# A change to a kernel

A Trainium2 kernel in raw Bass. Each change is traced through the code before it is run; then its result is given, and at the end why.

## The inputs

From the reference program:

~~~python
kernel_name = 'mk_recurrent_d1_jaxref_r8_fd75f4'
~~~

The reference program's inputs, by name, type and shape:

~~~text
L0_attn_hidden: float32 [2, 1024, 128]
L0_attn_norm1_w: float32 [128]
L0_attn_norm2_w: float32 [128]
L0_attn_g_wq: float32 [128, 128]
L0_attn_g_kv_down: float32 [128, 32]
L0_attn_g_k_up: float32 [32, 32]
L0_attn_g_v_up: float32 [32, 32]
L0_attn_g_wo: float32 [128, 128]
L0_attn_l_wq: float32 [128, 128]
L0_attn_l_wk: float32 [128, 32]
L0_attn_l_wv: float32 [128, 32]
L0_attn_l_wo: float32 [128, 128]
L0_ffn_router_weight: float32 [8, 128]
L0_ffn_router_bias: float32 [8]
L0_ffn_gate_up_proj: float32 [8, 512, 128]
L0_ffn_gate_up_proj_bias: float32 [8, 512]
L0_ffn_down_proj: float32 [8, 128, 256]
L0_ffn_down_proj_bias: float32 [8, 128]
~~~

## The kernel

This version passes the check below. Parts that the changes do not touch are left out, as marked.

~~~python
import concourse.bass as bass
from concourse import mybir
from contextlib import ExitStack
B, S, D = 2, 1024, 128
T = S // 128
H, KVH, HD = 16, 4, 8
J = H // KVH
WIN = 32
E, I = 8, 256
TOPK = 4
LIMIT, ALPHA = 7.0, 1.702
LN_EPS, RMS_EPS = 1e-5, 1e-6
HEADS = H + KVH
QK = HEADS * HD
PROJ = QK + KVH * HD
PARTS = 4
QKSCALE = 64.0
EXP_SCALE = 1.0 / (QKSCALE * QKSCALE * HD ** 0.5)
MAGIC = float(0x5F3759DF)
CH = 512
NCH = S // CH
IT = I // 128
WSCALE = 32.0
ACC = WSCALE * WSCALE
HU = NCH * E * IT
UNITS = [(b, t, kt) for b in range(B) for t in range(T) for kt in [t] + list(range(t))]
NU, NG = len(UNITS), len(UNITS) // B
ENDS = {u: UNITS[u][0] * T + UNITS[u][1] for u in range(NU) if u + 1 == NU or UNITS[u + 1][:2] != UNITS[u][:2]}
TURNS = {}
for end, tile in sorted(ENDS.items()):
    TURNS[max([end + 2] + [step + 2 for step in TURNS])] = tile
STAGES = [(b, ph) for ph in ("g", "l") for b in range(B)]
HT = T // 2
HH = HT * HEADS
LJ = 5 * T - 1
NQ, NR, NL = 11, 5, 5
NW = (4 * E + 2 * E) // 4
NGUW = E
def local_job(t, k):
    return 5 * t + k - (1 if t > 0 else 0)
def schedule():
    def spread(main, side):
        out, at = [], 0
        for i, m in enumerate(main):
            to = (i + 1) * len(side) // len(main)
            out += [m] + side[at:to]
            at = to
        return out
    def Q(qh, ks=range(NQ)):
        return [("Q", qh, k) for k in ks]
    def R(b):
        return [("R", b, k) for k in range(NR)]
    def G(lo, hi):
        return [("G", u) for u in range(lo, hi)]
    def result(b):
        return [("O", b * NCH + c) for c in range(NCH)]
    steps = []
    weights = [("W", n) for n in range(NW + 1)]
    steps += Q(0, range(3)) + spread(Q(0, range(3, NQ)), weights)
    steps += Q(1, range(2))
    def side(qh, gap, after):
        return [Q(qh, [k]) for k in range(2, 6)] + [gap[:1], Q(qh, [6, 7]) + gap[1:2], gap[2:], after][-4 if qh > 1 else -3:] \
            + [Q(qh, [k]) for k in (8, 9, 10)]
    between = [[] for _ in range(NU + 1)]
    def place(at, groups):
        for i, group in enumerate(groups):
            between[at + i] += group
    place(0, side(1, [], Q(2, [0, 1])))
    place(11, side(2, R(0)[:3], Q(3, [0, 1])))
    place(22, side(3, [], []))
    place(33, [R(0)[3:4], R(0)[4:]] + [Q(4, [0, 1])])
    place(NG + 2, side(4, R(1)[:3], Q(5, [0, 1])))
    place(NG + 14, side(5, [], []))
    place(NG + 26, [R(1)[3:4], R(1)[4:]])
    for u in range(-1, NU):
        steps += [("G", u)] + between[u + 1]
    fills = []
# ... lines 78 to 83 left out
    first = spread(sum(local[:T], []), Q(6) + Q(7))
# ... lines 85 to 88 left out
def gated_attention_moe_kernel(nc, hidden, n1, n2, g_wq, g_kvd, g_ku, g_vu, g_wo, l_wq, l_wk, l_wv, l_wo,
                               r_w, r_b, gu_w, gu_b, dn_w, dn_b, c32, c16, out):
    fp32, fp16, i32 = mybir.dt.float32, mybir.dt.float16, mybir.dt.int32
    ALU = mybir.AluOpType
    ACT = mybir.ActivationFunctionType
    AXX = mybir.AxisListType.X
    SCHEDULE = schedule()
    ctx = ExitStack()
    with ctx:
        def sb(name, shape, dt=fp32):
            return ctx.enter_context(nc.sbuf_tensor(name, shape, dt))
        def sem(name):
            return ctx.enter_context(nc.semaphore(name))
# ... lines 102 to 104 left out
        rope = {"g": k32[:, 192:320], "l": k32[:, 320:448]}
# ... lines 106 to 125 left out
        xT = sb("xT", [128, HT * 128])
        xh = sb("xh", [128, B, S], fp16)
        xl = sb("xl", [128, B, S], fp16)
        stats = sb("stats", [128, HT, 6])
        mv = sb("mv", [128, HT, 2])
        rs = sb("rs", [128, 4, HT])
        ntmp = sb("ntmp", [128, 2, HH])
        qk = sb("qk", [128, HH, HD])
        rot = sb("rot", [128, HH, HD])
        rtmp = sb("rtmp", [128, HH, HD])
        sq = sb("sq", [128, HH, HD])
        msq = sb("msq", [128, HH])
        rn = sb("rn", [128, HH])
# ... lines 139 to 142 left out
        P = sb("P", [128, 3, KVH * 512])
# ... lines 144 to 151 left out
        rank = sb("rank", [128, T * E])
# ... lines 153 to 165 left out
        ps = ctx.enter_context(nc.psum_tensor("ps", [128, 4096], fp32))
        def bank(i, n=1):
            return ps[:, i * 512:(i + n) * 512]
        PAIR = [bank(0, 2), bank(4, 2)]
        OB = [bank(2), bank(6)]
        M = bank(3)
        SIDE = bank(7)
        LS, LO = bank(0), bank(2)
        RING = [bank(4), bank(5), bank(6)]
        Y = bank(7)
        def q_banks(qh):
            if qh == 0:
                return [bank(0), bank(1), bank(2), bank(3), bank(0), bank(1), bank(2)]
            return [SIDE if qh < 6 else bank(1)] * 7
        w_dram = nc.dram_tensor("combine_rows", [B, E, S], fp32, kind="Internal").ap()
# ... lines 181 to 203 left out
        s_kTs = sem("kT_written")
        s_qt = sem("q_transposed")
        s_qTs = sem("qT_written")
# ... lines 207 to 249 left out
            def load_x(b, h):
                sp.dma_start(xs[:, b, h * HT:(h + 1) * HT, :],
                             hidden[b, h * HT * 128:(h + 1) * HT * 128, :].rearrange("(t p) d -> p t d", p=128)).then_inc(s_x[2 * b + h], 16)
# ... lines 253 to 288 left out
        def _(pe):
# ... lines 290 to 310 left out
            def qkv(qh, k):
                q, h = divmod(qh, 2)
                b, ph = STAGES[q]
                XT, PR0, PR1, LG, KT, QT0, QT1 = q_banks(qh)
                if k == 2:
                    if ph == "g":
                        pe.wait_ge(s_xn, qh + 1)
                    else:
                        pe.wait_ge(s_x1, b * T + (h + 1) * HT)
                    if qh > 0:
                        pe.wait_ge(s_qTs, 2 * qh)
                    if qh == 1:
                        pe.wait_ge(s_pe_, 6)
                    if qh == 4:
                        pe.wait_ge(s_wts, 2)
                    if qh == 6:
                        pe.wait_ge(s_ex, 2 * NU)
                    for i in range(HT):
                        last = nc.tensor.transpose(XT[:, i * 128:(i + 1) * 128], x[:, b, h * HT + i, :], ident)
                    last.then_inc(s_xtp, 1)
                if k == 3 or k == 4:
                    i = k - 3
                    if k == 3:
                        pe.wait_ge(s_xts, qh + 1)
                        if qh == 0:
                            pe.wait_ge(s_pe_, 4)
                        if qh == 4:
                            pe.wait_ge(s_pe_, 7)
                    else:
                        pe.wait_ge(s_pev, 2 * qh + 1)
                    for j in range(2):
                        last = nc.tensor.matmul((PR0, PR1)[i][:, j * PROJ:(j + 1) * PROJ], xT[:, (2 * i + j) * 128:(2 * i + j + 1) * 128],
                                                wproj[ph][:, :], start=True, stop=True)
                    last.then_inc(s_prj, 1)
                if k == 5 and ph == "g":
                    pe.wait_ge(s_pev, 2 * qh + 2)
                    for i in range(HT):
                        last = nc.tensor.matmul(LG[:, i * E:(i + 1) * E], xT[:, i * 128:(i + 1) * 128], rwT[:, :],
                                                start=True, stop=True)
                    last.then_inc(s_lg, 1)
                def turn(dst, t, head):
                    return nc.tensor.transpose(dst, stk[:, t * HEADS + head:t * HEADS + head + KVH, :, :].rearrange("p a b d -> p (a b d)"),
                                               k16[:, :])
                if k == 8:
                    pe.wait_ge(s_stk, qh + 1)
                    if qh == 0:
                        pe.wait_ge(s_att, 7 * 16)
                    for t in range(HT):
                        last = turn(KT.bitcast(fp16)[:, t * 128:(t + 1) * 128], t, H)
                    last.then_inc(s_kt, 1)
                if k == 9 or k == 10:
                    i = k - 9
                    if qh > 0:
                        pe.wait_ge(*((s_kTs, qh + 1) if i == 0 else (s_qTs, 2 * qh + 1)))
                    for a in range(2):
                        for j in range(J):
                            at = a * 512 + j * 128
                            last = turn((QT0, QT1)[i].bitcast(fp16)[:, at:at + 128], 2 * i + a, j * KVH)
                    last.then_inc(s_qt, 1)
            def router(b, k):
                if k >= 3:
                    i = k - 3
                    if i == 0:
                        pe.wait_ge(s_cw, b + 1)
                        pe.wait_ge(s_qTs, 8 + 4 * b)
                    else:
                        pe.wait_ge(s_wts, 2 * b + 1)
                    for j in range(HT):
                        last = nc.tensor.transpose(SIDE[0:E, j * 128:(j + 1) * 128], cw[:, i * HT + j, :], ident)
                    last.then_inc(s_wtp, 1)
            def scores(u, part):
                b, t, kt = UNITS[u]
                if kt == t and t in (0, HT) and part == 0:
                    pe.wait_ge(s_kTs, 2 * b + 1 + t // HT)
                    pe.wait_ge(s_qTs, 2 * (2 * b + 1 + t // HT))
                if u == 0 and part == 1:
                    pe.wait_ge(s_te, NW)
                    pe.wait_ge(s_tl, NGUW)
                if u > 0:
                    pe.wait_ge(s_ex, 2 * u + part - 1)
                for c in (2 * part, 2 * part + 1):
                    last = nc.tensor.matmul(PAIR[part][:, (c % 2) * 512:(c % 2 + 1) * 512], kz[:, b, c, kt * 128:(kt + 1) * 128],
                                            qT[:, b, t, :], start=True, stop=True)
                last.then_inc(s_sc, 1)
# ... lines 395 to 407 left out
            def o_transpose(p):
                if p > 0:
                    pe.wait_ge(s_x1, p)
                pe.wait_ge(s_o, p + 1)
                for j in range(J):
                    last = nc.tensor.transpose(M[:, j * 128:(j + 1) * 128], oT[:, p % 2, j * 128:(j + 1) * 128], ident)
                last.then_inc(s_ot, 1)
            def on_transpose(p):
                pe.wait_ge(s_on, p + 1)
                nc.tensor.transpose(M[:, 0:128], on[:, p % 2, :], ident).then_inc(s_ont, 1)
            def project_out(p):
                pe.wait_ge(s_ons, p + 1)
                nc.tensor.matmul(M[:, 128:256], onT[:, p % 2, :], wo["g" if p < B * T else "l"][:, :], start=True, stop=True).then_inc(s_wo, 1)
# ... lines 421 to 433 left out
            def local_scores(lt, k):
# ... lines 435 to 439 left out
                    pe.wait_ge(s_lex, n)
                if k == 0 and t in (0, HT):
                    qh = 2 * (B + b) + t // HT
                    pe.wait_ge(s_kTs, qh + 1)
                    pe.wait_ge(s_qTs, 2 * qh + 2)
                if k < 4:
                    last = nc.tensor.matmul(LS, kz[:, b, k, t * 128:(t + 1) * 128], qT[:, b, t, :], start=True, stop=True)
# ... lines 447 to 452 left out
            def local_pv(lt):
                b, t = divmod(lt, T)
                pe.wait_ge(s_o, B * T + lt)
                pe.wait_ge(s_lmk, b * LJ + local_job(t, 4 if t else 3) + 1)
                for c in range(KVH):
                    last = nc.tensor.matmul(LO[32 * c:32 * c + 32, :], v[:, b, t, c, :], P[:, lt % 3, c * 512:(c + 1) * 512],
                                            start=True, stop=t == 0)
                if t > 0:
                    for c in range(KVH):
                        last = nc.tensor.matmul(LO[32 * c:32 * c + 32, :].rearrange("p (j q) -> p j q", q=128)[:, :, 0:WIN],
                                                v[:, b, t - 1, c, :], Pp[:, lt % 2, c * 128:(c + 1) * 128], start=False, stop=True)
                last.then_inc(s_lpv, 1)
# ... lines 465 to 481 left out
                def hidden(quarter, m, done):
                    if m >= 3:
                        pe.wait_ge(s_gs if (m - 3) % 2 == 0 else s_us, (m - 3) // 2 + 1)
                    for w, src in ((guh, xh), (guh, xl), (gul, xh)):
                        last = nc.tensor.matmul(RING[m % 3], w[:, 4 * e + quarter, :], src[:, b, x0:x0 + CH],
                                                start=(w, src) == (guh, xh), stop=w is gul)
                    last.then_inc(done, 1)
# ... lines 489 to 511 left out
            def y_back(g, k):
                if k == 1:
                    pe.wait_ge(s_ys, g + 1)
                    for i in range(CH // 128):
                        last = nc.tensor.transpose(Y[:, i * 128:(i + 1) * 128], yT[:, i * 128:(i + 1) * 128], ident)
                    last.then_inc(s_yt, 1)
# ... lines 518 to 522 left out
        def _(act):
            def weights(n):
                if n >= NW:
                    return
                act.wait_ge(s_tp, n + 1)
                if n < NGUW:
                    nc.scalar.activation(guh[:, 4 * n:4 * n + 4, :].rearrange("p a b -> p (a b)"), RING[n % 3], ACT.Copy,
                                         scale=WSCALE).then_inc(s_te, 1)
                else:
                    m = 4 * (n - NGUW)
                    nc.scalar.activation(dnT[:, m:m + 4, :].rearrange("p a b -> p (a b)"), RING[n % 3], ACT.Copy,
                                         scale=0.5).then_inc(s_te, 1)
            def qkv(qh, k):
                q, h = divmod(qh, 2)
                b, ph = STAGES[q]
                banks = q_banks(qh)
                if k == 2:
                    act.wait_ge(s_xtp, qh + 1)
                    if qh > 0:
                        act.wait_ge(s_prj, 2 * qh)
                        act.wait_ge(s_lg, min(qh, 2 * B))
                        act.wait_ge(s_xl, min(qh, 2 * B))
                    nc.scalar.activation(xT[:, :], banks[0], ACT.Copy).then_inc(s_xts, 1)
                if k == 3 and ph == "g":
                    act.wait_ge(s_xts, qh + 1)
                    nc.scalar.activation(xh[:, b, h * HT * 128:(h + 1) * HT * 128], xT[:, :], ACT.Copy, scale=WSCALE).then_inc(s_xh, 1)
                if k in (9, 10) and qh in (0, 6, 7):
                    i = k - 9
                    act.wait_ge(s_qt, 2 * qh + i + 1)
                    if qh == 6:
                        act.wait_ge(s_pv, NU)
                    t = h * HT + 2 * i
                    nc.scalar.activation(qT[:, b, t:t + 2, :].rearrange("p a b -> p (a b)"), banks[5 + i].bitcast(fp16),
                                         ACT.Copy).then_inc(s_qTs, 1)
            def router(b, k):
                if k == 1:
                    act.wait_ge(s_lx, b + 1)
                    if b > 0:
                        act.wait_ge(s_wts, 2 * b)
                    nc.scalar.activation(cw[:, :, :], lg[:, b, :, :], ACT.Exp).then_inc(s_le, 1)
            def global_step(u):
                if 0 <= u < NU:
                    for part in range(2):
                        act.wait_ge(s_sc, 2 * u + part + 1)
                        if part == 0 and u >= 3:
                            act.wait_ge(s_pv, u - 2)
                        nc.scalar.activation(P[:, u % 3, part * 1024:(part + 1) * 1024], PAIR[part], ACT.Exp,
                                             scale=EXP_SCALE).then_inc(s_ex, 1)
# ... lines 571 to 608 left out
            def y_back(g, k):
                if k == 0:
                    act.wait_ge(s_y, g + 1)
                    nc.scalar.activation(yT[:, :], Y, ACT.Copy).then_inc(s_ys, 1)
                else:
                    c = g % NCH
                    act.wait_ge(s_yt, g + 1)
                    if c == 0 and g > 0:
                        act.wait_ge(s_st, g * 16)
                    nc.scalar.activation(ys[:, c * CH // 128:(c + 1) * CH // 128, :].rearrange("p t d -> p (t d)"), Y, ACT.Tanh,
                                         scale=0.5).then_inc(s_yth, 1)
# ... lines 620 to 624 left out
        def _(pool):
# ... lines 626 to 633 left out
            nc.gpsimd.memset(Pp[:, :, :], 0.0).then_inc(s_zero, 1)
            def qkv(qh, k):
                h, ph = qh % 2, STAGES[qh // 2][1]
                if k == 4:
                    pool.wait_ge(s_pev, 2 * qh + 2)
                    if qh > 0:
                        pool.wait_ge(s_stk, qh)
                    nc.gpsimd.tensor_tensor(sq[:, :, :], qk[:, :, :], qk[:, :, :], ALU.mult).then_inc(s_sq, 1)
                    heads = lambda a: a[:, :, :].rearrange("p (t h) d -> p t h d", t=HT)
                    cos = rope[ph][:, h * HT * HD:(h + 1) * HT * HD].rearrange("p (t o d) -> p t o d", t=HT, o=1) \
                        .to_broadcast([128, HT, HEADS, HD])
                    nc.gpsimd.tensor_tensor(heads(rot), heads(qk), cos, ALU.mult).then_inc(s_cos, 1)
            def global_step(u):
                if 0 <= u < NU and UNITS[u][1] == UNITS[u][2]:
                    for part in range(2):
                        pool.wait_ge(s_ex, 2 * u + part + 1)
                        p = P[:, u % 3, part * 1024:(part + 1) * 1024].rearrange("p (h q) -> p h q", q=128)
                        nc.gpsimd.affine_select(out=p, in_=p, compare_op=ALU.is_ge, fill=0.0, base=0,
                                                pattern=[[0, 8], [1, 128]], channel_multiplier=-1).then_inc(s_mk, 1)
# ... lines 653 to 667 left out
            def ffn(n, part):
                if part == 1 and 1 <= n <= B * HU:
                    m = n - 1
                    g, r = divmod(m, E * IT)
                    e = r // IT
                    if r % (E * IT // 2) == 0:
                        pool.wait_ge(s_wb[2 * r // (E * IT)], 16 * (g + 1))
                    pool.wait_ge(s_a, m + 1)
                    if m >= 2:
                        pool.wait_ge(s_dn, m - 1)
                    nc.gpsimd.tensor_tensor(aw[:, m % 2, :], up[:, m % 2, :], wb[:, e, :], ALU.mult).then_inc(s_aw, 1)
# ... lines 679 to 683 left out
        def _(dve):
            linked = [0]
            def link(ins):
                ins.then_inc(s_link, 1)
                linked[0] += 1
                dve.wait_ge(s_link, linked[0])
            def rsqrt(y, x, n):
                t0, t1 = ntmp[:, 0, 0:n], ntmp[:, 1, 0:n]
                link(nc.vector.tensor_scalar(y.bitcast(i32), x.bitcast(i32), -0.5, MAGIC, ALU.mult, ALU.add))
                for _ in range(3):
                    link(nc.vector.scalar_tensor_tensor(t0, y, -0.5, y, ALU.mult, ALU.mult))
                    link(nc.vector.tensor_tensor(t1, t0, x, ALU.mult))
                    link(nc.vector.scalar_tensor_tensor(y, t1, 1.5, y, ALU.add, ALU.mult))
            def bcast(ap, n):
                m = ap.shape[1]
                return ap.rearrange("p (m o) -> p m o", o=1).to_broadcast([128, m, n])
            flat = lambda a: a[:, :, :].rearrange("p a d -> p (a d)")
            def projection_weights(ph):
                return nc.vector.tensor_scalar(wproj[ph][:, 0:H * HD].rearrange("p (j c d) -> p j c d", j=J, c=KVH),
                                               wq_in[ph][:, :].rearrange("p (c j d) -> p j c d", j=J, c=KVH),
                                               norm_w[ph][:, 0:1], None, ALU.mult)
# ... lines 705 to 721 left out
            def qkv(qh, k):
                q, h = divmod(qh, 2)
                b, ph = STAGES[q]
                banks = q_banks(qh)
                ts = range(h * HT, (h + 1) * HT)
                if k == 0 and ph == "g":
                    dve.wait_ge(s_x[qh], 16)
                    for i, t in enumerate(ts):
                        last = nc.vector.bn_stats(stats[:, i, :], xs[:, b, t, :])
                    link(last)
                    for i in range(HT):
                        last = nc.vector.bn_aggr(mv[:, i, :], stats[:, i, :])
                    link(last)
                    link(nc.vector.tensor_scalar(rs[:, 2, :], mv[:, :, 1], LN_EPS, None, ALU.add))
                    rsqrt(rs[:, 0, :], rs[:, 2, :], HT)
                    for i, t in enumerate(ts):
                        last = nc.vector.tensor_scalar(x[:, b, t, :], xs[:, b, t, :], mv[:, i, 0:1], rs[:, 0, i:i + 1],
                                                       ALU.subtract, ALU.mult)
                    last.then_inc(s_xn, 1)
                if k == 0 and ph == "l":
                    s4 = flat(rtmp)[:, 0:HT * D].rearrange("p (t d) -> p t d", t=HT)
                    xx = x[:, b, h * HT:(h + 1) * HT, :]
                    dve.wait_ge(s_x1, b * T + (h + 1) * HT)
                    link(nc.vector.tensor_tensor(s4, xx, xx, ALU.mult))
                    link(nc.vector.tensor_reduce(rs[:, 2, :], s4, AXX, ALU.add))
                    link(nc.vector.tensor_scalar(rs[:, 3, :], rs[:, 2, :], 1.0 / D, RMS_EPS, ALU.mult, ALU.add))
                if k == 1:
                    if ph == "g":
                        link(nc.vector.tensor_tensor(rs[:, 3, :], rs[:, 0, :], rs[:, 0, :], ALU.mult))
                        link(nc.vector.tensor_tensor(rs[:, 3, :], rs[:, 3, :], mv[:, :, 1], ALU.mult))
                        link(nc.vector.tensor_scalar(rs[:, 3, :], rs[:, 3, :], RMS_EPS, None, ALU.add))
                    rsqrt(rs[:, 1, :], rs[:, 3, :], HT)
                if k == 3 or k == 4:
                    i = k - 3
                    if qh == 0:
                        dve.wait_ge(s_zero, 5)
                    if ph == "l" and h == 0:
                        dve.wait_ge(s_pv, (b + 1) * NG)
                    dve.wait_ge(s_prj, 2 * qh + i + 1)
                    src = banks[1 + i][:, 0:2 * PROJ].rearrange("p (t n) -> p t n", t=2)
# ... lines 762 to 765 left out
                    nc.vector.tensor_tensor(v[:, b, t:t + 2, :, 0:HD], src[:, :, QK:PROJ].rearrange("p t (c d) -> p t c d", c=KVH),
                                            r.rearrange("p (t o q) -> p t o q", o=1, q=1).to_broadcast([128, 2, KVH, HD]), ALU.mult) \
                        .then_inc(s_pev, 1)
                if k == 5:
                    dve.wait_ge(s_pev, 2 * qh + 2)
                    sin = rope[ph][:, (T + h * HT) * HD:(T + (h + 1) * HT) * HD].rearrange("p (t o d w) -> p t o d w", t=HT, o=1, w=2)
                    q5 = qk[:, :, :].rearrange("p (t h) (d w) -> p t h d w", t=HT, w=2)
# ... lines 773 to 775 left out
                                                sin[:, :, :, :, w].to_broadcast([128, HT, HEADS, HD // 2]), ALU.mult)
                    dve.wait_ge(s_sq, qh + 1)
                    link(nc.vector.tensor_reduce(msq[:, :], sq[:, :, :], AXX, ALU.add))
                    c = 1.0 / (QKSCALE * QKSCALE)
                    link(nc.vector.tensor_scalar(msq[:, :], msq[:, :], c / HD, c * RMS_EPS, ALU.mult, ALU.add))
                    rsqrt(rn[:, :], msq[:, :], HH)
                if k == 6:
                    dve.wait_ge(s_cos, qh + 1)
                    link(nc.vector.tensor_tensor(flat(rot), flat(rot), flat(rtmp), ALU.add))
                    link(nc.vector.tensor_tensor(rot[:, :, :], rot[:, :, :], bcast(rn[:, :], HD), ALU.mult))
                    if qh > 0:
                        dve.wait_ge(s_qt, 2 * qh)
                    link(nc.vector.tensor_copy(stk[:, :, 0, :], rot[:, :, :]))
                if k == 7:
                    link(nc.vector.tensor_tensor(stk[:, :, 3, :], rot[:, :, :], stk[:, :, 0, :], ALU.subtract))
                    st = stk[:, :, :, :].rearrange("p (t h) w d -> p t h w d", t=HT)
                    nc.vector.tensor_copy(st[:, :, 0:H, 1, :], st[:, :, 0:H, 0, :])
                    nc.vector.tensor_copy(st[:, :, 0:H, 2, :], st[:, :, 0:H, 3, :])
                    nc.vector.tensor_copy(st[:, :, H:HEADS, 1, :], st[:, :, H:HEADS, 3, :])
                    nc.vector.tensor_copy(st[:, :, H:HEADS, 2, :], st[:, :, H:HEADS, 0, :]).then_inc(s_stk, 1)
                if k == 8:
                    dve.wait_ge(s_kt, qh + 1)
                    at = h * HT * 128
                    for c in range(KVH):
                        last = nc.vector.tensor_copy(kz[32 * c:32 * c + 32, b, c, at:at + HT * 128],
                                                     banks[4].bitcast(fp16)[32 * c:32 * c + 32, 0:HT * 128])
                    last.then_inc(s_kTs, 1)
                if k in (9, 10) and qh in (1, 2, 3, 4, 5):
                    i = k - 9
                    dve.wait_ge(s_qt, 2 * qh + i + 1)
                    t = h * HT + 2 * i
                    nc.vector.tensor_copy(qT[:, b, t:t + 2, :].rearrange("p a b -> p (a b)"), banks[5 + i].bitcast(fp16)).then_inc(s_qTs, 1)
                if ph == "g":
                    if k == 5:
                        dve.wait_ge(s_lg, qh + 1)
                        rbb = rb[:, :].rearrange("p (o e) -> p o e", o=1).to_broadcast([128, HT, E])
                        nc.vector.tensor_tensor(lg[:, b, h * HT:(h + 1) * HT, :], banks[3][:, 0:HT * E].rearrange("p (t e) -> p t e", e=E),
                                                rbb, ALU.add).then_inc(s_lgs, 1)
                    if k == (9 if qh == 0 else 4):
                        dve.wait_ge(s_xh, qh + 1)
                        at = slice(h * HT * 128, (h + 1) * HT * 128)
                        nc.vector.scalar_tensor_tensor(xl[:, b, at], xT[:, :], WSCALE, xh[:, b, at], ALU.mult, ALU.subtract).then_inc(s_xl, 1)
            def router(b, k):
                lgf = lg[:, b, :, :].rearrange("p t e -> p (t e)")
                gt, eq = pair_gt[:, :], pair_eq[:, :]
                if k == 0:
                    dve.wait_ge(s_lgs, 2 * b + 2)
                    mine = bcast(lgf, E).rearrange("p (t e) f -> p t e f", t=T)
                    other = lg[:, b, :, :].rearrange("p t (o e) -> p t o e", o=1).to_broadcast([128, T, E, E])
                    cube = lambda a: a.rearrange("p (t e f) -> p t e f", t=T, e=E)
                    nc.vector.tensor_tensor(cube(gt), other, mine, ALU.is_gt)
                    link(nc.vector.tensor_tensor(cube(eq), other, mine, ALU.is_equal))
                    link(nc.vector.tensor_reduce(mx[:, 0, :], lg[:, b, :, :], AXX, ALU.max))
                    nc.vector.tensor_tensor(lg[:, b, :, :], lg[:, b, :, :], bcast(mx[:, 0, :], E), ALU.subtract).then_inc(s_lx, 1)
                if k == 1:
                    before = earlier.rearrange("p (o e) -> p o e", o=1).to_broadcast([128, T, E * E])
                    rows = eq.rearrange("p (t e) -> p t e", t=T)
                    link(nc.vector.tensor_tensor(rows, rows, before, ALU.mult))
                    link(nc.vector.tensor_tensor(gt, gt, eq, ALU.add))
                    link(nc.vector.tensor_reduce(rank[:, :], gt.rearrange("p (a f) -> p a f", f=E), AXX, ALU.add))
                if k == 2:
                    dve.wait_ge(s_le, b + 1)
                    cwf = cw[:, :, :].rearrange("p t e -> p (t e)")
                    link(nc.vector.scalar_tensor_tensor(cwf, rank[:, :], TOPK - 0.5, cwf, ALU.is_lt, ALU.mult))
                    link(nc.vector.tensor_reduce(mx[:, 0, :], cw[:, :, :], AXX, ALU.add))
                    link(nc.vector.reciprocal(mx[:, 1, :], mx[:, 0, :]))
                    nc.vector.tensor_tensor(cw[:, :, :], cw[:, :, :], bcast(mx[:, 1, :], E), ALU.mult).then_inc(s_cw, 1)
                if k >= 3:
                    i = k - 3
                    dve.wait_ge(s_wtp, 2 * b + i + 1)
                    nc.vector.tensor_copy(wT[:, b, i * HT * 128:(i + 1) * HT * 128], SIDE[0:E, :]).then_inc(s_wts, 1)
            def o_normalise(p):
                dve.wait_ge(s_ot, p + 1)
                o = M.rearrange("p (j c d) -> p j c d", j=J, c=KVH)
                link(nc.vector.reciprocal(rec[:, p % 2, :].rearrange("p (j c) -> p j c", j=J), o[:, :, :, HD]))
                nc.vector.tensor_tensor(on[:, p % 2, :].rearrange("p (c j d) -> p j c d", c=KVH, j=J), o[:, :, :, 0:HD],
                                        rec[:, p % 2, :].rearrange("p (j c o) -> p j c o", j=J, o=1).to_broadcast([128, J, KVH, HD]),
                                        ALU.mult).then_inc(s_on, 1)
            def on_evacuate(p):
                dve.wait_ge(s_ont, p + 1)
                nc.vector.tensor_copy(onT[:, p % 2, :], M[:, 0:128]).then_inc(s_ons, 1)
            def residual(p):
                dve.wait_ge(s_wo, p + 1)
                xt = x[:, (p // T) % B, p % T, :]
                nc.vector.tensor_tensor(xt, M[:, 128:256], xt, ALU.add).then_inc(s_x1, 1)
            def global_step(u):
                if u - 2 in TURNS:
                    residual(TURNS[u - 2])
                if u - 1 in TURNS:
                    on_evacuate(TURNS[u - 1])
                if u in TURNS:
                    o_normalise(TURNS[u])
                if u - 1 in ENDS:
                    p = ENDS[u - 1]
                    dve.wait_ge(s_pv, u)
                    nc.vector.tensor_copy(oT[:, p % 2, :], OB[p % 2]).then_inc(s_o, 1)
            def local_step(lt, k):
                if lt > 0:
                    p = B * T + lt - 1
                    if k == 2:
                        o_normalise(p)
                    if k == 3:
                        on_evacuate(p)
                    if k == 4:
                        residual(p)
            def ffn(n, part):
                if 1 <= n <= B * HU and part == 0:
                    m = n - 1
                    dve.wait_ge(s_us, m + 1)
                    nc.vector.tensor_scalar(up[:, m % 2, :], up[:, m % 2, :], 1.0 + LIMIT, 1.0 - LIMIT, ALU.min, ALU.max)
                    dve.wait_ge(s_th, m + 1)
                    link(nc.vector.scalar_tensor_tensor(sig[:, m % 2, :], sig[:, m % 2, :], 1.0, gate[:, m % 2, :], ALU.add, ALU.mult))
                    nc.vector.tensor_tensor(up[:, m % 2, :], up[:, m % 2, :], sig[:, m % 2, :], ALU.mult).then_inc(s_a, 1)
                if n < B * HU and part == 1:
                    dve.wait_ge(s_gs, n + 1)
                    nc.vector.tensor_scalar(gate[:, n % 2, :], gate[:, n % 2, :], LIMIT, None, ALU.min).then_inc(s_gm, 1)
            def y_back(g, k):
                if k == 1:
                    c = g % NCH
                    dve.wait_ge(s_yth, g + 1)
                    y = ys[:, c * CH // 128:(c + 1) * CH // 128, :].rearrange("p t d -> p (t d)")
                    nc.vector.scalar_tensor_tensor(y, y, 1.0, Y, ALU.add, ALU.mult).then_inc(s_yd, 1)
            def result(g):
                b, c = divmod(g, NCH)
                ts = slice(c * CH // 128, (c + 1) * CH // 128)
                part = lambda a: a.rearrange("p t d -> p (t d)")
                y = part(ys[:, ts, :])
                dve.wait_ge(s_x1, (B + b) * T + (c + 1) * CH // 128)
                dve.wait_ge(s_yd, g + 1)
                link(nc.vector.scalar_tensor_tensor(y, y, 0.5, part(x[:, b, ts, :]), ALU.mult, ALU.mult))
                nc.vector.tensor_tensor(y, y, part(xs[:, b, ts, :]), ALU.add).then_inc(s_out, 1)
# ... lines 907 to 916 left out
_INS = ["L0_attn_hidden", "L0_attn_norm1_w", "L0_attn_norm2_w", "L0_attn_g_wq", "L0_attn_g_kv_down", "L0_attn_g_k_up",
# ... lines 918 to 920 left out
def _constants():
    import numpy as np
    f = np.float32
    parts = [np.eye(128, dtype=f), np.tile(np.tril(np.ones((E, E), f), -1).reshape(1, -1), (128, 1))]
    for base in (1000000.0, 10000.0):
        inv = (f(1.0) / f(base) ** (np.arange(0, HD, 2, dtype=f) / f(HD))).astype(f)
        ang = np.arange(S, dtype=f)[:, None] * inv[None, :]
        cos, sin = np.cos(ang), np.sin(ang)
        for a in (np.stack([cos, cos], -1), np.stack([-sin, sin], -1)):
            parts.append(a.reshape(T, 128, HD).transpose(1, 0, 2).reshape(128, T * HD).astype(f))
    return np.ascontiguousarray(np.concatenate(parts, 1)), np.eye(128, dtype=np.float16)
def kernel(**inputs):
# ... lines 933 to 939 left out
    for name, a in [(n, _np.ascontiguousarray(inputs[n])) for n in _INS] + [("const32", c32), ("const16", c16)]:
        arrays[f"in_{name}_dram"] = a
        args.append(nc.dram_tensor(f"in_{name}_dram", a.shape, _mybir.dt.from_np(a.dtype), kind="ExternalInput").ap())
    args.append(nc.dram_tensor("out_0_dram", (B, S, D), _mybir.dt.float32, kind="ExternalOutput").ap())
# ... lines 944 to 947 left out
~~~

## The check

Each version is built for the chip and then run in the instruction-level simulator with its race detector on. The run must end, and the outputs must be finite and agree with the reference within bounds. A version can fail by a data race, a semaphore race, a deadlock, NaN or inf, wrong values, a read of memory that it has not written, or a refusal by the build. The simulator fills memory that was never written with NaN and refuses most reads of bytes that still belong to an earlier tile.

## Change 1, to the kernel above

~~~diff
--- before.py
+++ after.py
@@ -33,7 +33,10 @@
 HT = T // 2
 HH = HT * HEADS
 LJ = 5 * T - 1
-NQ, NR, NL = 11, 5, 5
+NL = 5
+Q_STEPS = ("stats", "std", "norm", "rms", "xT", "project0", "project1", "logits", "rope", "newton1", "newton2",
+           "rotate", "split", "stack", "kT0", "kT1", "qT0", "qT1")
+R_STEPS = ("compare", "max", "rank", "choose", "weigh", "wT0", "wT1")
 NW = (4 * E + 2 * E) // 4
 NGUW = E
 def local_job(t, k):
@@ -46,32 +49,40 @@
             out += [m] + side[at:to]
             at = to
         return out
-    def Q(qh, ks=range(NQ)):
-        return [("Q", qh, k) for k in ks]
-    def R(b):
-        return [("R", b, k) for k in range(NR)]
+    def Q(qh, first="stats", last="qT1"):
+        return [("Q", qh, k) for k in Q_STEPS[Q_STEPS.index(first):Q_STEPS.index(last) + 1]]
+    def R(b, first="compare", last="wT1"):
+        return [("R", b, k) for k in R_STEPS[R_STEPS.index(first):R_STEPS.index(last) + 1]]
     def G(lo, hi):
         return [("G", u) for u in range(lo, hi)]
     def result(b):
         return [("O", b * NCH + c) for c in range(NCH)]
     steps = []
     weights = [("W", n) for n in range(NW + 1)]
-    steps += Q(0, range(3)) + spread(Q(0, range(3, NQ)), weights)
-    steps += Q(1, range(2))
-    def side(qh, gap, after):
-        return [Q(qh, [k]) for k in range(2, 6)] + [gap[:1], Q(qh, [6, 7]) + gap[1:2], gap[2:], after][-4 if qh > 1 else -3:] \
-            + [Q(qh, [k]) for k in (8, 9, 10)]
+    steps += Q(0, "stats", "xT") + spread(Q(0, "project0"), weights)
+    steps += Q(1, "stats", "rms")
     between = [[] for _ in range(NU + 1)]
     def place(at, groups):
         for i, group in enumerate(groups):
             between[at + i] += group
-    place(0, side(1, [], Q(2, [0, 1])))
-    place(11, side(2, R(0)[:3], Q(3, [0, 1])))
-    place(22, side(3, [], []))
-    place(33, [R(0)[3:4], R(0)[4:]] + [Q(4, [0, 1])])
-    place(NG + 2, side(4, R(1)[:3], Q(5, [0, 1])))
-    place(NG + 14, side(5, [], []))
-    place(NG + 26, [R(1)[3:4], R(1)[4:]])
+    def one_by_one(items):
+        return [[item] for item in items]
+    place(0, one_by_one(Q(1, "xT", "project1")) + [Q(1, "logits", "rope"), Q(1, "newton1", "newton2")] + one_by_one(Q(1, "rotate", "rotate"))
+          + [Q(1, "split", "stack"), Q(1, "kT0", "kT1")] + one_by_one(Q(1, "qT0", "qT1")))
+    place(4, one_by_one(Q(2, "stats", "rms")))
+    at = 10
+    for qh in range(2, 6):
+        if qh == 4:
+            place(NG, one_by_one(R(0, "wT0")))
+            at = NG + 2
+        place(at, one_by_one(Q(qh, "xT", "split")[:4 if qh < 4 else 3] + Q(qh, "rope", "split")) + [Q(qh, "stack", "kT0")]
+              + one_by_one(Q(qh, "kT1")))
+        if qh < 5:
+            place(at + 4, one_by_one(Q(qh + 1, "stats", "rms")))
+        if qh in (3, 5):
+            place(at, one_by_one(R(qh // 4, "compare", "weigh")))
+        at += 12 if qh < 4 else 11
+    place(at, one_by_one(R(1, "wT0")))
     for u in range(-1, NU):
         steps += [("G", u)] + between[u + 1]
     fills = []
@@ -312,7 +323,7 @@
                 q, h = divmod(qh, 2)
                 b, ph = STAGES[q]
                 XT, PR0, PR1, LG, KT, QT0, QT1 = q_banks(qh)
-                if k == 2:
+                if k == "xT":
                     if ph == "g":
                         pe.wait_ge(s_xn, qh + 1)
                     else:
@@ -328,9 +339,9 @@
                     for i in range(HT):
                         last = nc.tensor.transpose(XT[:, i * 128:(i + 1) * 128], x[:, b, h * HT + i, :], ident)
                     last.then_inc(s_xtp, 1)
-                if k == 3 or k == 4:
-                    i = k - 3
-                    if k == 3:
+                if k in ("project0", "project1"):
+                    i = int(k[-1])
+                    if i == 0:
                         pe.wait_ge(s_xts, qh + 1)
                         if qh == 0:
                             pe.wait_ge(s_pe_, 4)
@@ -342,7 +353,7 @@
                         last = nc.tensor.matmul((PR0, PR1)[i][:, j * PROJ:(j + 1) * PROJ], xT[:, (2 * i + j) * 128:(2 * i + j + 1) * 128],
                                                 wproj[ph][:, :], start=True, stop=True)
                     last.then_inc(s_prj, 1)
-                if k == 5 and ph == "g":
+                if k == "logits" and ph == "g":
                     pe.wait_ge(s_pev, 2 * qh + 2)
                     for i in range(HT):
                         last = nc.tensor.matmul(LG[:, i * E:(i + 1) * E], xT[:, i * 128:(i + 1) * 128], rwT[:, :],
@@ -351,25 +362,25 @@
                 def turn(dst, t, head):
                     return nc.tensor.transpose(dst, stk[:, t * HEADS + head:t * HEADS + head + KVH, :, :].rearrange("p a b d -> p (a b d)"),
                                                k16[:, :])
-                if k == 8:
+                if k == "kT0":
                     pe.wait_ge(s_stk, qh + 1)
                     if qh == 0:
                         pe.wait_ge(s_att, 7 * 16)
                     for t in range(HT):
                         last = turn(KT.bitcast(fp16)[:, t * 128:(t + 1) * 128], t, H)
                     last.then_inc(s_kt, 1)
-                if k == 9 or k == 10:
-                    i = k - 9
+                if k in ("qT0", "qT1"):
+                    i = int(k[-1])
                     if qh > 0:
-                        pe.wait_ge(*((s_kTs, qh + 1) if i == 0 else (s_qTs, 2 * qh + 1)))
+                        pe.wait_ge(*((s_kTs, 2 * qh + 2) if i == 0 else (s_qTs, 2 * qh + 1)))
                     for a in range(2):
                         for j in range(J):
                             at = a * 512 + j * 128
                             last = turn((QT0, QT1)[i].bitcast(fp16)[:, at:at + 128], 2 * i + a, j * KVH)
                     last.then_inc(s_qt, 1)
             def router(b, k):
-                if k >= 3:
-                    i = k - 3
+                if k in ("wT0", "wT1"):
+                    i = int(k[-1])
                     if i == 0:
                         pe.wait_ge(s_cw, b + 1)
                         pe.wait_ge(s_qTs, 8 + 4 * b)
@@ -381,7 +392,7 @@
             def scores(u, part):
                 b, t, kt = UNITS[u]
                 if kt == t and t in (0, HT) and part == 0:
-                    pe.wait_ge(s_kTs, 2 * b + 1 + t // HT)
+                    pe.wait_ge(s_kTs, 2 * (2 * b + 1 + t // HT))
                     pe.wait_ge(s_qTs, 2 * (2 * b + 1 + t // HT))
                 if u == 0 and part == 1:
                     pe.wait_ge(s_te, NW)
@@ -440,7 +451,7 @@
                     pe.wait_ge(s_lex, n)
                 if k == 0 and t in (0, HT):
                     qh = 2 * (B + b) + t // HT
-                    pe.wait_ge(s_kTs, qh + 1)
+                    pe.wait_ge(s_kTs, 2 * qh + 2)
                     pe.wait_ge(s_qTs, 2 * qh + 2)
                 if k < 4:
                     last = nc.tensor.matmul(LS, kz[:, b, k, t * 128:(t + 1) * 128], qT[:, b, t, :], start=True, stop=True)
@@ -536,18 +547,18 @@
                 q, h = divmod(qh, 2)
                 b, ph = STAGES[q]
                 banks = q_banks(qh)
-                if k == 2:
+                if k == "xT":
                     act.wait_ge(s_xtp, qh + 1)
                     if qh > 0:
                         act.wait_ge(s_prj, 2 * qh)
                         act.wait_ge(s_lg, min(qh, 2 * B))
                         act.wait_ge(s_xl, min(qh, 2 * B))
                     nc.scalar.activation(xT[:, :], banks[0], ACT.Copy).then_inc(s_xts, 1)
-                if k == 3 and ph == "g":
+                if k == "project0" and ph == "g":
                     act.wait_ge(s_xts, qh + 1)
                     nc.scalar.activation(xh[:, b, h * HT * 128:(h + 1) * HT * 128], xT[:, :], ACT.Copy, scale=WSCALE).then_inc(s_xh, 1)
-                if k in (9, 10) and qh in (0, 6, 7):
-                    i = k - 9
+                if k in ("qT0", "qT1") and qh in (0, 6, 7):
+                    i = int(k[-1])
                     act.wait_ge(s_qt, 2 * qh + i + 1)
                     if qh == 6:
                         act.wait_ge(s_pv, NU)
@@ -555,7 +566,7 @@
                     nc.scalar.activation(qT[:, b, t:t + 2, :].rearrange("p a b -> p (a b)"), banks[5 + i].bitcast(fp16),
                                          ACT.Copy).then_inc(s_qTs, 1)
             def router(b, k):
-                if k == 1:
+                if k == "rank":
                     act.wait_ge(s_lx, b + 1)
                     if b > 0:
                         act.wait_ge(s_wts, 2 * b)
@@ -634,7 +645,7 @@
             nc.gpsimd.memset(Pp[:, :, :], 0.0).then_inc(s_zero, 1)
             def qkv(qh, k):
                 h, ph = qh % 2, STAGES[qh // 2][1]
-                if k == 4:
+                if k == "project1":
                     pool.wait_ge(s_pev, 2 * qh + 2)
                     if qh > 0:
                         pool.wait_ge(s_stk, qh)
@@ -687,10 +698,11 @@
                 ins.then_inc(s_link, 1)
                 linked[0] += 1
                 dve.wait_ge(s_link, linked[0])
-            def rsqrt(y, x, n):
+            def rsqrt(y, x, n, newton=(0, 1, 2)):
                 t0, t1 = ntmp[:, 0, 0:n], ntmp[:, 1, 0:n]
-                link(nc.vector.tensor_scalar(y.bitcast(i32), x.bitcast(i32), -0.5, MAGIC, ALU.mult, ALU.add))
-                for _ in range(3):
+                if 0 in newton:
+                    link(nc.vector.tensor_scalar(y.bitcast(i32), x.bitcast(i32), -0.5, MAGIC, ALU.mult, ALU.add))
+                for _ in newton:
                     link(nc.vector.scalar_tensor_tensor(t0, y, -0.5, y, ALU.mult, ALU.mult))
                     link(nc.vector.tensor_tensor(t1, t0, x, ALU.mult))
                     link(nc.vector.scalar_tensor_tensor(y, t1, 1.5, y, ALU.add, ALU.mult))
@@ -724,7 +736,7 @@
                 b, ph = STAGES[q]
                 banks = q_banks(qh)
                 ts = range(h * HT, (h + 1) * HT)
-                if k == 0 and ph == "g":
+                if k == "stats" and ph == "g":
                     dve.wait_ge(s_x[qh], 16)
                     for i, t in enumerate(ts):
                         last = nc.vector.bn_stats(stats[:, i, :], xs[:, b, t, :])
@@ -733,26 +745,28 @@
                         last = nc.vector.bn_aggr(mv[:, i, :], stats[:, i, :])
                     link(last)
                     link(nc.vector.tensor_scalar(rs[:, 2, :], mv[:, :, 1], LN_EPS, None, ALU.add))
+                if k == "std" and ph == "g":
                     rsqrt(rs[:, 0, :], rs[:, 2, :], HT)
+                if k == "norm" and ph == "g":
                     for i, t in enumerate(ts):
                         last = nc.vector.tensor_scalar(x[:, b, t, :], xs[:, b, t, :], mv[:, i, 0:1], rs[:, 0, i:i + 1],
                                                        ALU.subtract, ALU.mult)
                     last.then_inc(s_xn, 1)
-                if k == 0 and ph == "l":
+                if k == "stats" and ph == "l":
                     s4 = flat(rtmp)[:, 0:HT * D].rearrange("p (t d) -> p t d", t=HT)
                     xx = x[:, b, h * HT:(h + 1) * HT, :]
                     dve.wait_ge(s_x1, b * T + (h + 1) * HT)
                     link(nc.vector.tensor_tensor(s4, xx, xx, ALU.mult))
                     link(nc.vector.tensor_reduce(rs[:, 2, :], s4, AXX, ALU.add))
                     link(nc.vector.tensor_scalar(rs[:, 3, :], rs[:, 2, :], 1.0 / D, RMS_EPS, ALU.mult, ALU.add))
-                if k == 1:
+                if k == "rms":
                     if ph == "g":
                         link(nc.vector.tensor_tensor(rs[:, 3, :], rs[:, 0, :], rs[:, 0, :], ALU.mult))
                         link(nc.vector.tensor_tensor(rs[:, 3, :], rs[:, 3, :], mv[:, :, 1], ALU.mult))
                         link(nc.vector.tensor_scalar(rs[:, 3, :], rs[:, 3, :], RMS_EPS, None, ALU.add))
                     rsqrt(rs[:, 1, :], rs[:, 3, :], HT)
-                if k == 3 or k == 4:
-                    i = k - 3
+                if k in ("project0", "project1"):
+                    i = int(k[-1])
                     if qh == 0:
                         dve.wait_ge(s_zero, 5)
                     if ph == "l" and h == 0:
@@ -766,7 +780,7 @@
                     nc.vector.tensor_tensor(v[:, b, t:t + 2, :, 0:HD], src[:, :, QK:PROJ].rearrange("p t (c d) -> p t c d", c=KVH),
                                             r.rearrange("p (t o q) -> p t o q", o=1, q=1).to_broadcast([128, 2, KVH, HD]), ALU.mult) \
                         .then_inc(s_pev, 1)
-                if k == 5:
+                if k == "rope":
                     dve.wait_ge(s_pev, 2 * qh + 2)
                     sin = rope[ph][:, (T + h * HT) * HD:(T + (h + 1) * HT) * HD].rearrange("p (t o d w) -> p t o d w", t=HT, o=1, w=2)
                     q5 = qk[:, :, :].rearrange("p (t h) (d w) -> p t h d w", t=HT, w=2)
@@ -776,72 +790,79 @@
                                                 sin[:, :, :, :, w].to_broadcast([128, HT, HEADS, HD // 2]), ALU.mult)
                     dve.wait_ge(s_sq, qh + 1)
                     link(nc.vector.tensor_reduce(msq[:, :], sq[:, :, :], AXX, ALU.add))
+                if k == "newton1":
                     c = 1.0 / (QKSCALE * QKSCALE)
                     link(nc.vector.tensor_scalar(msq[:, :], msq[:, :], c / HD, c * RMS_EPS, ALU.mult, ALU.add))
-                    rsqrt(rn[:, :], msq[:, :], HH)
-                if k == 6:
+                    rsqrt(rn[:, :], msq[:, :], HH, (0,))
+                if k == "newton2":
+                    rsqrt(rn[:, :], msq[:, :], HH, (1, 2))
+                if k == "rotate":
                     dve.wait_ge(s_cos, qh + 1)
                     link(nc.vector.tensor_tensor(flat(rot), flat(rot), flat(rtmp), ALU.add))
                     link(nc.vector.tensor_tensor(rot[:, :, :], rot[:, :, :], bcast(rn[:, :], HD), ALU.mult))
+                if k == "split":
                     if qh > 0:
                         dve.wait_ge(s_qt, 2 * qh)
                     link(nc.vector.tensor_copy(stk[:, :, 0, :], rot[:, :, :]))
-                if k == 7:
                     link(nc.vector.tensor_tensor(stk[:, :, 3, :], rot[:, :, :], stk[:, :, 0, :], ALU.subtract))
+                if k == "stack":
                     st = stk[:, :, :, :].rearrange("p (t h) w d -> p t h w d", t=HT)
                     nc.vector.tensor_copy(st[:, :, 0:H, 1, :], st[:, :, 0:H, 0, :])
                     nc.vector.tensor_copy(st[:, :, 0:H, 2, :], st[:, :, 0:H, 3, :])
                     nc.vector.tensor_copy(st[:, :, H:HEADS, 1, :], st[:, :, H:HEADS, 3, :])
                     nc.vector.tensor_copy(st[:, :, H:HEADS, 2, :], st[:, :, H:HEADS, 0, :]).then_inc(s_stk, 1)
-                if k == 8:
+                if k in ("kT0", "kT1"):
+                    i = int(k[-1])
                     dve.wait_ge(s_kt, qh + 1)
                     at = h * HT * 128
-                    for c in range(KVH):
+                    for c in (2 * i, 2 * i + 1):
                         last = nc.vector.tensor_copy(kz[32 * c:32 * c + 32, b, c, at:at + HT * 128],
                                                      banks[4].bitcast(fp16)[32 * c:32 * c + 32, 0:HT * 128])
                     last.then_inc(s_kTs, 1)
-                if k in (9, 10) and qh in (1, 2, 3, 4, 5):
-                    i = k - 9
+                if k in ("qT0", "qT1") and qh in (1, 2, 3, 4, 5):
+                    i = int(k[-1])
                     dve.wait_ge(s_qt, 2 * qh + i + 1)
                     t = h * HT + 2 * i
                     nc.vector.tensor_copy(qT[:, b, t:t + 2, :].rearrange("p a b -> p (a b)"), banks[5 + i].bitcast(fp16)).then_inc(s_qTs, 1)
                 if ph == "g":
-                    if k == 5:
+                    if k == "logits":
                         dve.wait_ge(s_lg, qh + 1)
                         rbb = rb[:, :].rearrange("p (o e) -> p o e", o=1).to_broadcast([128, HT, E])
                         nc.vector.tensor_tensor(lg[:, b, h * HT:(h + 1) * HT, :], banks[3][:, 0:HT * E].rearrange("p (t e) -> p t e", e=E),
                                                 rbb, ALU.add).then_inc(s_lgs, 1)
-                    if k == (9 if qh == 0 else 4):
+                    if k == ("kT1" if qh == 0 else "logits"):
                         dve.wait_ge(s_xh, qh + 1)
                         at = slice(h * HT * 128, (h + 1) * HT * 128)
                         nc.vector.scalar_tensor_tensor(xl[:, b, at], xT[:, :], WSCALE, xh[:, b, at], ALU.mult, ALU.subtract).then_inc(s_xl, 1)
             def router(b, k):
                 lgf = lg[:, b, :, :].rearrange("p t e -> p (t e)")
                 gt, eq = pair_gt[:, :], pair_eq[:, :]
-                if k == 0:
+                if k == "compare":
                     dve.wait_ge(s_lgs, 2 * b + 2)
                     mine = bcast(lgf, E).rearrange("p (t e) f -> p t e f", t=T)
                     other = lg[:, b, :, :].rearrange("p t (o e) -> p t o e", o=1).to_broadcast([128, T, E, E])
                     cube = lambda a: a.rearrange("p (t e f) -> p t e f", t=T, e=E)
                     nc.vector.tensor_tensor(cube(gt), other, mine, ALU.is_gt)
                     link(nc.vector.tensor_tensor(cube(eq), other, mine, ALU.is_equal))
+                if k == "max":
                     link(nc.vector.tensor_reduce(mx[:, 0, :], lg[:, b, :, :], AXX, ALU.max))
                     nc.vector.tensor_tensor(lg[:, b, :, :], lg[:, b, :, :], bcast(mx[:, 0, :], E), ALU.subtract).then_inc(s_lx, 1)
-                if k == 1:
+                if k == "rank":
                     before = earlier.rearrange("p (o e) -> p o e", o=1).to_broadcast([128, T, E * E])
                     rows = eq.rearrange("p (t e) -> p t e", t=T)
                     link(nc.vector.tensor_tensor(rows, rows, before, ALU.mult))
                     link(nc.vector.tensor_tensor(gt, gt, eq, ALU.add))
+                if k == "choose":
                     link(nc.vector.tensor_reduce(rank[:, :], gt.rearrange("p (a f) -> p a f", f=E), AXX, ALU.add))
-                if k == 2:
                     dve.wait_ge(s_le, b + 1)
                     cwf = cw[:, :, :].rearrange("p t e -> p (t e)")
                     link(nc.vector.scalar_tensor_tensor(cwf, rank[:, :], TOPK - 0.5, cwf, ALU.is_lt, ALU.mult))
+                if k == "weigh":
                     link(nc.vector.tensor_reduce(mx[:, 0, :], cw[:, :, :], AXX, ALU.add))
                     link(nc.vector.reciprocal(mx[:, 1, :], mx[:, 0, :]))
                     nc.vector.tensor_tensor(cw[:, :, :], cw[:, :, :], bcast(mx[:, 1, :], E), ALU.mult).then_inc(s_cw, 1)
-                if k >= 3:
-                    i = k - 3
+                if k in ("wT0", "wT1"):
+                    i = int(k[-1])
                     dve.wait_ge(s_wtp, 2 * b + i + 1)
                     nc.vector.tensor_copy(wT[:, b, i * HT * 128:(i + 1) * HT * 128], SIDE[0:E, :]).then_inc(s_wts, 1)
             def o_normalise(p):
~~~

### Trace

1. The diff, hunk by hunk.
- Constants: `NQ`, `NR` go; 18 names in `Q_STEPS` and 7 in `R_STEPS` come.
- Schedule: new slots for many Q and R pieces in `between`.
- PE `qkv`: names replace numbers; `qT0` waits `s_kTs` at `2 * qh + 2`.
- PE `router`, `scores`, `local_scores`: names; `s_kTs` thresholds doubled.
- ACT `qkv`, `router`: names. Pool `qkv`: `"project1"`.
- DVE `rsqrt`: argument `newton`.
- DVE `qkv`: step 0 becomes stats/std/norm; old step 5 becomes logits/rope/newton1/newton2; rotate, split and stack are separate; the kz copy is halved with one `s_kTs` increment per half; `xl` moves to `logits` or `kT1`. Buffers: `rs`, `mv`, `rtmp`, `msq`, `rn`, `ntmp`, `rot`, `stk`, `kz`, `xl`.
- DVE `router`: compare/max/rank/choose/weigh, on `pair_gt`, `pair_eq`, `mx`, `cw`, `rank`.

2. Slot numbers. NG = 1+2+...+8 = 36 and NU = 72. `between[n]` follows G(n-1). Q1: xT 0, project0 1, project1 2, logits and rope 3, both newtons 4, rotate 5, split and stack 6, kT0 and kT1 7, qT0 8, qT1 9. Q2 stats to rms: 4 to 7. With `at` = 10, Q2 has 4+5+1+3 = 13 groups, 10 to 22. Q3 takes 22 to 34. Then `at` = 38 and Q4 (no logits) has 12 groups, 38 to 49. Q5 takes 49 to 60, and the last R(1) pieces follow from 60. All indices are below NU + 1.

3. `s_kTs` counts. Each qh now adds two. For qh = 0, qT0 has no wait, as before; for qh = 1 it waits 4, which both halves supply; for qh = 7 it waits 16. `scores` at (b=0, t=0) waits 2, at (0,4) waits 4, at (1,0) waits 6, at (1,4) waits 8. The kz halves c = 0,1 and c = 2,3 cover KVH = 4. U = 10 needs Q1, whose slot 9 comes after G(8); u = 36 needs Q2, ending at slot 22; u = 46 needs Q3, ending at 34. The PE body of `global_step` is left out, but a lookahead of one unit leaves these in time. The counts close.

4. Does splitting `rsqrt` lose Newton state? `(0,)` does the seed and one iteration, `(1, 2)` two more without a seed. State lives in `rn` and `msq`; `t0`, `t1` are rewritten at each iteration. Another `rsqrt` on `ntmp` between the two calls is harmless, and every operation is linked. Three iterations in total, as before.

5. Is `rs` overwritten too early? `rs[:, 1, :]` is written by rms. Q2 rms is at 7, after Q1 project1 at 2; Q3 rms at 17, after Q2 project1 at 12; Q4 rms at 29, after Q3 project1 at 24; Q5 rms at 45, after Q4 project1 at 40. The `mv` and `rs[:, 0]` values of one qh are consumed by its own norm and rms before another stats. No clash.

6. `xl` moves to `logits`. It still reads `xT` after `s_xh`, and ACT's next write of `xT` has `act.wait_ge(s_xl, min(qh, 2 * B))`. Q1 xT needs `s_xl` 1, given at Q0 kT1, which precedes it on the schedule. Q4 needs 4, given by Q3 logits at 25. PE's logits wait only on `s_pev`, already issued. No cycle.

7. SIDE bank. R(0) wT0 at 36 waits `s_qTs` 8, complete with Q3 qT1 at 34; Q4 xT at 38 waits `s_wts` 2. R(1) wT0 is appended to slot 60 behind Q5 qT1 and waits `s_qTs` 12, which is 2 times 6. Between these, bank 7 has one user at a time.

8. Router. R(0) compare to weigh runs at 22 to 26; compare needs `s_lgs` 2, from Q0 and Q1. `max` overwrites `lg[:, b]` after both comparisons, and `link` follows the second. ACT's exp at `rank` waits `s_lx`, and `choose` waits `s_le`, both issued earlier. R(1) at 49 to 53 needs `s_lgs` 4, from Q3 logits at 25, and `s_wts` 2. Ordered.

9. Which other scratch is live across the wider spread? `rtmp`. The rope step writes it (its destination lines are partly left out), and rotate reads it: `tensor_tensor(flat(rot), flat(rot), flat(rtmp), ALU.add)`. For phase "l", stats also writes it: `s4 = flat(rtmp)[:, 0:HT * D]`, then `link(nc.vector.tensor_tensor(s4, xx, xx, ALU.mult))`. HH * HD = 80 * 8 = 640 floats per partition; s4 covers the first 512.

10. Does a local stats fall between rope and rotate? Q3 with `at` = 22: xT 22, project0 23, project1 24, logits 25, rope 26, newton1 27, newton2 28, rotate 29. `if qh < 5: place(at + 4, ...Q(qh + 1, "stats", "rms"))` puts Q4 stats at 26. The Q3 placement ran first, so `between[26]` holds rope(3) and then stats(4). STAGES[2] is (0, "l"), so stats(4) squares x into `rtmp`. Its wait `s_x1 >= 4` is already met: TURNS puts tile 3 at 11, with its residual in step 13. Thus rotate(3) at 29 adds x squared in place of the sine term in 512 of 640 columns.

11. The same for Q4 with `at` = 38: rope 41, rotate 44, stats(5) at 42. Its wait of 8 is met by the residual of tile 7 in step 39. `rtmp` is lost again. Q2 with stats(3) at 14 is phase "g" and does not touch `rtmp`. In the before version `Q(4, [0, 1])` sat at 34, past Q3, and `Q(5, [0, 1])` came after Q4's step 7, so the lifetimes did not overlap.

12. What class is this? All accesses are on DVE. Rope's writes precede its linked `msq` reduce, stats' write is linked, and rotate comes later still. Everything is ordered and initialised, so this is neither a race nor unwritten memory. `rot` for b = 1, tiles 4 to 7, gets q and k with terms of size x squared, while `rn` comes from the true `sq`. The normalised q and k are then no longer bounded. The exponent has no max subtraction, so with small projection weights an overflow to inf is possible, but the weight scale is not printed.

13. Forecast: semaphore counts, banks and Newton state hold, and the slots build. The fault met on every schedule is `rtmp` overwritten by stats(4) and stats(5) before rotate(3) and rotate(4). It should show as finite but wrong outputs, with inf as the lesser possibility.

Verdict before the run: it gives wrong values (chance of passing: 4 in 100).

### Result

The version produced NaN or inf.

~~~text
NonfiniteError: dt.float32@ps_set:[[4096, 128], [1, 1024]]_acted has 17 nonfinite elements, 0.012969970703125%
~~~

## Trying a fix

Steps 9 to 11 found it. The message's [1, 1024] view of `ps` has the shape of a `PAIR`, so it fits `rotate(3)` spoiling global q and k. Likely huge `rot` overflows in fp16 `stk`; 17 of 131072 elements give 0.01297 percent. Squares need scratch dead after rope: `sq`.

~~~diff
--- before.py
+++ after.py
@@ -754,5 +754,5 @@
                     last.then_inc(s_xn, 1)
                 if k == "stats" and ph == "l":
-                    s4 = flat(rtmp)[:, 0:HT * D].rearrange("p (t d) -> p t d", t=HT)
+                    s4 = flat(sq)[:, 0:HT * D].rearrange("p (t d) -> p t d", t=HT)
                     xx = x[:, b, h * HT:(h + 1) * HT, :]
                     dve.wait_ge(s_x1, b * T + (h + 1) * HT)
~~~

`sq` is last read by the linked reduce in rope, and stats(4) and stats(5) follow rope(3) and rope(4). Pool refills it for qh = 4 and 5 only after `s_pev` reaches 10 and 12, increments that follow the stats on DVE. `rtmp` then survives to rotate, and no space or count is added. The remaining risk is a fault in the local phase that the first one hid, or a use of `sq` in left-out lines. Chance of passing: 90 in 100.

The patched version passed the check.

The run confirms that moving the squares to `sq` cures the overwrite in the simulator; the patched version was not run on a chip. It does not confirm "Likely huge `rot` overflows in fp16 `stk`": an infinite q entry would spoil at least a column of 128 scores, an infinite k entry at least 512, yet 17 were nonfinite. Local stats must now stay behind the preceding rope and ahead of the `s_pev` increments that let Pool write `sq` again. Placing them after rotate is another mend.

## Why change 1 failed

Scratch must survive from its write to its last read, whichever phase borrows it. The lines that name rope's destination are left out, so its write to `rtmp` is inferred from rotate's read. The patch moves only the squares off `rtmp`, and its pass supports that inference. Before the change, order protected these lines: `place(33, ...)` put `Q(4, [0, 1])` in its third group, at slot 35, after Q3's rotate.

The nonfinite values more likely arise in `ACT.Exp`. Correctly normalised heads of 8 values give an exponent of at most about 8 / 8 ** 0.5 = 2.8, taking unit rms, while fp32 exp overflows near 88.7. Growth of about 5.6 times in both q and k can reach that. An fp16 overflow of `stk` needs a normalised value above about 1023, because `QKSCALE` is 64. A batch 1 unit from u = 46 on fits, though the unit is not named.

DVE performs these accesses in this order, so a chip would receive the same corrupted operands.

The trace in hindsight. Steps 9 to 11 found the cause, and their slots in the changed schedule recount correctly. Step 11 misplaces the earlier version's `Q(4, [0, 1])`: it sat at 35, not 34; that is still past Q3, so the conclusion holds.

Step 13 chose wrongly: "It should show as finite but wrong outputs, with inf as the lesser possibility". Step 12 had already noted the lost bound and the missing max subtraction. The printed code shows an unclamped `ACT.Exp` with `EXP_SCALE`, squares that are never negative, and `rn` built from other data. That made overflow a serious candidate. The input scale is not printed, so certainty was not available.

Step 12 is also too wide in saying that tiles 4 to 7 get wrong "q and k". 512 columns are 64 head rows of 8. Three tiles take 60 rows, so tiles 4, 5 and 6 are hit entirely, but in tile 7 only the first four query heads are; its K rows stay right. The second overwrite, stats(5) in slot 42 before rotate(4) in slot 44, is real, and the patched version removes it too.

To carry over. When a schedule change interleaves steps of two work items, check every shared scratch buffer from write to last read, across phases that use it for other purposes. If corrupted values reach an unclamped exponential after a normaliser computed from different data, weigh overflow before finite error.
